# Attention weights for the weighing step of layer 0 kept in spare PSUM columns instead of SBUF

A Trainium2 kernel in raw Bass, reviewed for correctness before it was run.

## The reference

~~~python
import numpy as np
import jax
import jax.numpy as jnp
def _softmax(x, axis=-1):
    return jax.nn.softmax(x, axis=axis)
def _gelu(x):
    return jax.nn.gelu(x, approximate=True)
def _silu(x):
    return jax.nn.silu(x)
def _sigmoid(x):
    return jax.nn.sigmoid(x)
def _layernorm(x, axis=-1, eps=1e-05):
    m = jnp.mean(x, axis=axis, keepdims=True)
    v = jnp.var(x, axis=axis, keepdims=True)
    return (x - m) / jnp.sqrt(v + eps)
def _scatter_add(tgt, idx, src, axis=0):
    return tgt.at[idx].add(src)
def _segment_sum(src, seg, n):
    return jax.ops.segment_sum(src, seg, n)
kernel_name = 'mk_gnn_preln_d2_gnn_r64_608392'
def setup_inputs(seed: int=0):
    np.random.seed(seed)
    _w = jnp.asarray
    def _rec_inputs():
        import jax
        import jax.numpy as jnp
        _gk = jax.random.key(seed)
        x = -0.0005121 + 1.001 * jax.random.normal(jax.random.fold_in(_gk, 1), (100000, 64), jnp.float32)
        src = jax.random.randint(jax.random.fold_in(_gk, 2), (25000,), 0, 100000, jnp.int32)
        dst = jnp.minimum((100000 * jax.random.uniform(jax.random.fold_in(_gk, 3), (25000,)) ** 2.0).astype(jnp.int32), 99999)
        _o = jnp.argsort(dst, stable=True)
        src = src[_o]
        dst = dst[_o]
        edge_attr_3 = 0.000438201 + 0.99985 * jax.random.normal(jax.random.fold_in(_gk, 12), (25000, 3), jnp.float32)
        edge_weight = jax.random.uniform(jax.random.fold_in(_gk, 14), (25000,), jnp.float32, 0.0, 0.999999)
        return (x, src, dst, edge_attr_3, edge_weight)
    x, src, dst, edge_attr_3, edge_weight = _rec_inputs()
    def _L0_gnn_setup():
        import jax, jax.numpy as jnp
        import numpy as np
        N_NODES = 50000
        N_EDGES = 500000
        FEAT = 64
        HEADS = 4
        key = jax.random.key(seed)
        ks = jax.random.split(key, 8)
        x = jax.random.normal(ks[0], (N_NODES, FEAT), jnp.float32)
        edge_index = jax.random.randint(ks[1], (2, N_EDGES), 0, N_NODES)
        edge_vec = jax.random.normal(ks[2], (N_EDGES, 3), jnp.float32)
        edge_len = jax.random.uniform(ks[3], (N_EDGES,), jnp.float32)
        w_proj = jax.random.normal(ks[4], (HEADS, FEAT, FEAT), jnp.float32) / np.float32(np.sqrt(FEAT))
        xav = np.float32(np.sqrt(6.0 / (HEADS + FEAT)))
        radial_score = jax.random.uniform(ks[5], (HEADS, FEAT), jnp.float32, -xav, xav)
        tangential_score = jax.random.uniform(ks[6], (HEADS, FEAT), jnp.float32, -xav, xav)
        radial_distance_scale = jnp.array(1.0, jnp.float32)
        w_out = jax.random.normal(ks[7], (FEAT, FEAT), jnp.float32) / np.float32(np.sqrt(FEAT))
        return {'x': x, 'edge_index': edge_index, 'edge_vec': edge_vec, 'edge_len': edge_len, 'w_proj': w_proj, 'radial_score': radial_score, 'tangential_score': tangential_score, 'radial_distance_scale': radial_distance_scale, 'w_out': w_out}
    _L0_gnn_all = _L0_gnn_setup()
    _L0_gnn_in = {k: v for k, v in _L0_gnn_all.items() if k in ('w_proj', 'radial_score', 'tangential_score', 'radial_distance_scale', 'w_out')}
    del _L0_gnn_all
    def _L1_gnn_setup():
        import jax, jax.numpy as jnp
        import numpy as np
        N_NODES = 100000
        N_EDGES = 18750
        HID = 64
        N_LAYERS = 3
        GAMMA = -0.45
        ZETA = 1.05
        key = jax.random.key(seed)
        ks = jax.random.split(key, 8)
        s = 0.05
        return {'features': jax.random.normal(ks[0], (N_NODES, HID), jnp.float32), 'nb_W': jax.random.normal(ks[1], (N_LAYERS, HID, HID), jnp.float32) * s, 'nb_b': jnp.zeros((N_LAYERS, HID), jnp.float32), 'self_W': jax.random.normal(ks[2], (N_LAYERS, HID, HID), jnp.float32) * s, 'self_b': jnp.zeros((N_LAYERS, HID), jnp.float32), 'att1_W': jax.random.normal(ks[3], (N_LAYERS, 2 * HID, HID), jnp.float32) * s, 'att1_b': jnp.zeros((N_LAYERS, HID), jnp.float32), 'att2_W': jax.random.normal(ks[4], (N_LAYERS, HID, 1), jnp.float32) * s, 'att2_b': jnp.zeros((N_LAYERS, 1), jnp.float32), 'row': jax.random.randint(ks[5], (N_EDGES,), 0, N_NODES, jnp.int32), 'col': jax.random.randint(ks[6], (N_EDGES,), 0, N_NODES, jnp.int32)}
    _L1_gnn_all = _L1_gnn_setup()
    _L1_gnn_in = {k: v for k, v in _L1_gnn_all.items() if k in ('nb_W', 'nb_b', 'self_W', 'self_b', 'att1_W', 'att1_b', 'att2_W', 'att2_b')}
    del _L1_gnn_all
    return {'x': x, 'src': src, 'dst': dst, 'edge_attr_3': edge_attr_3, 'edge_weight': edge_weight, 'L0_gnn_w_proj': _L0_gnn_in['w_proj'], 'L0_gnn_radial_score': _L0_gnn_in['radial_score'], 'L0_gnn_tangential_score': _L0_gnn_in['tangential_score'], 'L0_gnn_radial_distance_scale': _L0_gnn_in['radial_distance_scale'], 'L0_gnn_w_out': _L0_gnn_in['w_out'], 'L1_gnn_nb_W': _L1_gnn_in['nb_W'], 'L1_gnn_nb_b': _L1_gnn_in['nb_b'], 'L1_gnn_self_W': _L1_gnn_in['self_W'], 'L1_gnn_self_b': _L1_gnn_in['self_b'], 'L1_gnn_att1_W': _L1_gnn_in['att1_W'], 'L1_gnn_att1_b': _L1_gnn_in['att1_b'], 'L1_gnn_att2_W': _L1_gnn_in['att2_W'], 'L1_gnn_att2_b': _L1_gnn_in['att2_b']}
def reference(x, src, dst, edge_attr_3, edge_weight, L0_gnn_w_proj, L0_gnn_radial_score, L0_gnn_tangential_score, L0_gnn_radial_distance_scale, L0_gnn_w_out, L1_gnn_nb_W, L1_gnn_nb_b, L1_gnn_self_W, L1_gnn_self_b, L1_gnn_att1_W, L1_gnn_att1_b, L1_gnn_att2_W, L1_gnn_att2_b):
    import jax
    import jax.numpy as jnp
    def _L0_gnn_ref(x, edge_index, edge_vec, edge_len, w_proj, radial_score, tangential_score, radial_distance_scale, w_out):
        import jax, jax.numpy as jnp
        import numpy as np
        N_NODES = 50000
        N_EDGES = 500000
        FEAT = 64
        HEADS = 4
        sender, receiver = (edge_index[0], edge_index[1])
        num_nodes = x.shape[0]
        proj = jnp.einsum('nf,hfg->nhg', x, w_proj)
        delta = proj[sender] - proj[receiver]
        radial_logits = jnp.einsum('ehf,hf->eh', delta, radial_score) - radial_distance_scale * edge_len[:, None]
        tangential_logits = jnp.einsum('ehf,hf->eh', delta, tangential_score)
        def seg_softmax_msg(logits):
            m = jax.ops.segment_max(logits, receiver, num_segments=num_nodes)
            e = jnp.exp(logits - m[receiver])
            s = jax.ops.segment_sum(e, receiver, num_segments=num_nodes)
            alpha = e / s[receiver]
            return jax.ops.segment_sum(alpha[:, :, None] * delta, receiver, num_segments=num_nodes)
        out = seg_softmax_msg(radial_logits) + seg_softmax_msg(tangential_logits)
        out = out.mean(axis=1)
        out = jnp.nan_to_num(out)
        return x + out @ w_out
    def _L1_gnn_ref(features, nb_W, nb_b, self_W, self_b, att1_W, att1_b, att2_W, att2_b, row, col):
        import jax, jax.numpy as jnp
        import numpy as np
        N_NODES = 100000
        N_EDGES = 18750
        HID = 64
        N_LAYERS = 3
        GAMMA = -0.45
        ZETA = 1.05
        n = features.shape[0]
        x = features
        out = features
        for l in range(N_LAYERS):
            f1 = jax.nn.relu(x[row] @ nb_W[l] + nb_b[l])
            f2 = jax.nn.relu(x[col] @ self_W[l] + self_b[l])
            h = jax.nn.relu(jnp.concatenate([f1, f2], axis=1) @ att1_W[l] + att1_b[l])
            log_alpha = (h @ att2_W[l] + att2_b[l])[:, 0]
            mask = jnp.clip(jax.nn.sigmoid(log_alpha) * (ZETA - GAMMA) + GAMMA, 0.0, 1.0)
            rowsum = jax.ops.segment_sum(mask, row, num_segments=n) + 1e-06
            d_inv_sqrt = jnp.clip(rowsum ** (-0.5), 0.0, 10.0)
            vals = mask * d_inv_sqrt[row] * d_inv_sqrt[col]
            x = jax.ops.segment_sum(vals[:, None] * x[col], row, num_segments=n)
            out = out + x
        return out
    edge_index = jnp.stack([src, dst])
    h = jnp.maximum(_layernorm(x, axis=-1), 0.0)
    x = x + _L0_gnn_ref(h, edge_index, edge_attr_3, edge_weight, L0_gnn_w_proj, L0_gnn_radial_score, L0_gnn_tangential_score, L0_gnn_radial_distance_scale, L0_gnn_w_out)
    h = jnp.maximum(_layernorm(x, axis=-1), 0.0)
    x = x + _L1_gnn_ref(h, L1_gnn_nb_W, L1_gnn_nb_b, L1_gnn_self_W, L1_gnn_self_b, L1_gnn_att1_W, L1_gnn_att1_b, L1_gnn_att2_W, L1_gnn_att2_b, src, dst)
    return x
_drawn_inputs = setup_inputs
def setup_inputs(seed=0):
    import zlib
    import numpy as np
    out = dict(_drawn_inputs(seed))
    spreads = {'L1_gnn_nb_b': (0.0, 0.8),
     'L1_gnn_self_b': (0.0, 0.8),
     'L1_gnn_att1_b': (0.0, 0.8),
     'L1_gnn_att2_b': (0.0, 0.311)}
    factors = {'edge_weight': 8.0,
     'L0_gnn_radial_score': 3.219,
     'L0_gnn_tangential_score': 3.19,
     'L1_gnn_self_W': 2.755}
    for name, (base, spread) in spreads.items():
        noise = np.random.default_rng([zlib.crc32(name.encode()), seed]).standard_normal(out[name].shape)
        drawn = base * np.exp(spread * noise) if base else spread * noise
        out[name] = jnp.asarray(drawn.astype(out[name].dtype))
    for name, factor in factors.items():
        out[name] = (out[name] * factor).astype(out[name].dtype)
    return out
~~~

## The kernel before

This version passed the check below.

Parts that the change does not touch are left out, as marked.

~~~python
from contextlib import ExitStack
import numpy as np
import concourse.bass as bass
from concourse import mybir
F32 = mybir.dt.float32
BF16 = mybir.dt.bfloat16
I32 = mybir.dt.int32
ALU = mybir.AluOpType
ACT = mybir.ActivationFunctionType
AX = mybir.AxisListType
ds = bass.ds
P = 128
N, F = 100000, 64
E = 25000
HEADS, LAYERS = 4, 3
H8 = 2 * HEADS
GAMMA, ZETA = -0.45, 1.05
LN_EPS = 1e-5
TE = 126
T = 200
HT = T // 2
SLOTS = T * TE
C = 4
NCH = T // C
RING = 5
DEEP = 12
LEAD = 8
FARS = 3
ROWF = 2 * F + H8
AHEAD = 4
PAIRS_IN = 16 * T // RING
SORT = 32768
SW = SORT // P
HALF = N // 2
COLS = 98
OFFSET = 1 << 23
FLIP = -2147483648 + 32767
NOWHERE = 2.0e6
FAR = 1.0e6
# ... lines 40 to 43 left out
FOUND = 37
def sought(c):
    return range(4 * c // 3, 4 * (c + 1) // 3)
NOROW = SL1 + 256
LOW = -1.0e38
HUGE = 3.4028234663852886e38
HC = 16
KC = 13
TS16 = HC * KC
SCAN = KC * TE
RW = 8
DCH = 96
DEPTH = 5
RUN_IDS = [[*range(DCH + 2)], [*range(49)], [*range(49, DCH + 2)]]
FETCHED = 24
def dense_of_step(c):
    return (2 * c - 1 if c else 0, 2 * c if 0 < c < NCH - 1 else None)
TAILP = (N - P * RW * DCH) // (2 * RW)
assert P * RW * DCH + 2 * RW * TAILP == N
def build(nc, a, out):
    ctx = ExitStack()
    with ctx:
        def sb(name, shape, dt=F32):
            return ctx.enter_context(nc.sbuf_tensor(name, shape, dt))
        def sem(name):
            return ctx.enter_context(nc.semaphore(name))
        def dram(name, shape, dt=F32):
            return nc.dram_tensor(name, shape, dt, kind="Internal").ap()
# ... lines 72 to 76 left out
        NTROW = 128 + TS16 * 128 + 128
# ... lines 78 to 96 left out
        KA, KB = b1[:, 0:512], b1[:, 512:1024]
        NI = b1[:, 1024:1536].bitcast(I32)
        NF = b1[:, 1536:2048]
        EI = b1[:, 2048:2560].bitcast(I32)
        T1t, T2t = b1[:, 2560:3072], b1[:, 3072:3584]
        SG = b1[:, 4352:4368]
        PI = b1[:, 4368:4369].bitcast(I32)
        PB = b1[:, 4369:4376].bitcast(I32)
        TR = b1[0:HT, 4400:4400 + 512].bitcast(I32)
# ... lines 106 to 110 left out
        ND = ndf[:, 0:254].rearrange("r (q j) -> r q j", j=127)
# ... lines 112 to 114 left out
        NE = b1[0:HT, 9080:9080 + 252].rearrange("r (q j) -> r q j", j=126)
        SM0 = b1[0:HT, 9400:9528].bitcast(BF16).rearrange("r (q j) -> r q j", j=128)
        NX = ndf[0:RB1, 254:512]
        NXr = b2[0:RB1, 2000:2258]
        EX, EXr = b2[0:RB1, 2300:2556], b2[0:RB1, 2600:2856]
        NP, EP = b2[0:RB1, 2900:3158], b2[0:RB1, 3200:3456]
        SC, SN = b2[0:RB1, 3500:3756], b2[0:RB1, 3800:4056]
        FULL = b2[0:RB1, 4060:4061]
        N48 = b2[0:RB1, 4061:4062]
        SMB = b2[0:RB1, 4100:4228].bitcast(BF16)
        PIX = [b2[0:RB1, 4300 + k * RB1:4300 + (k + 1) * RB1] for k in range(2)]
        PADT = b1[0:1, 9700:9700 + NTROW - 128 - T * 128]
        HM = b2[0:RB1, 8996:8998]
        T2 = b2[0:RB1, 9000:9256]
        EQ = [b2[0:RB1, 9300 + k * 256:9556 + k * 256] for k in range(2)]
        STEPM = b2[0:RB1, 9820:9820 + RB1]
# ... lines 131 to 136 left out
        G = sb("G", [P, 2, C, 2, F])
        XC = sb("XC", [P, 2, C, 2, F])
        SQ = sb("SQ", [P, 2, C, 2, F])
        VS = sb("VS", [P, 2, C, F])
        TS = sb("TS", [P, 2, C, F])
# ... lines 142 to 148 left out
        DSTC = b2[:, 10000:10000 + 2 * SW]
        EHR = b2[0:HT, 4500:4628].bitcast(BF16).rearrange("r (q j) -> r q j", j=128)
        PAY = b2[:, 4700:4700 + T].bitcast(I32)
        GR = regs[:, 0:DEEP * 8 * F].rearrange("p (r c d f) -> p r c d f", c=C, d=2, f=F)
        GE = [[regs[:, 6600 + (2 * k + h) * 256:6856 + (2 * k + h) * 256].bitcast(BF16) for h in range(2)] for k in range(2)]
        EIDS = [regs[:, 7624 + k * 256:7880 + k * 256].bitcast(BF16) for k in range(2)]
        SQH = [[regs[:, 8136 + (2 * k + h) * 256:8392 + (2 * k + h) * 256].bitcast(BF16) for h in range(2)] for k in range(2)]
        LT = regs[:, 9160:9160 + 588].bitcast(BF16).rearrange("p (h k j) -> p h k j", h=2, k=3)
        PICK0 = [regs[:, 9760 + k * COLS:9760 + (k + 1) * COLS] for k in range(2 * C)]
        SRCF = late[:, 2 * T:2 * T + 4 * C]
        hotb = sb("hotb", [P, 4])
        Zs = [t_[:, :, :, :, :].rearrange("p b c d f -> p (b c d f)").rearrange("p (c h f) -> p c h f", c=C, f=F) for t_ in (G, XC)]
        ZTs = [SQ[:, :, :, :, :].rearrange("p b c d f -> p (b c d f)"), den[:, 1024:2048]]
        LGP = regs[:, 9480:9480 + TS16 * H8]
        BT = den[:, 3200:3200 + TS16 * HEADS].rearrange("p (t h) -> p t h", h=HEADS)
        MB = [regs[0:F, k * 256:(k + 1) * 256].bitcast(BF16) for k in range(4)]
        GH = [den[0:F, 2048 + k * 512:2560 + k * 512] for k in range(2)]
        CARRY = [den[0:F, 4100 + k:4101 + k] for k in range(2)]
        EIDD = [regs[:, 2048 + k * 256:2304 + k * 256].bitcast(BF16) for k in range(2)]
        GED = [[regs[:, 4800 + (2 * k + h) * 256:5056 + (2 * k + h) * 256].bitcast(BF16) for h in range(2)] for k in range(2)]
        SQD = [regs[:, 8000 + h * 256:8256 + h * 256].bitcast(BF16) for h in range(2)]
        PICKD = [regs[:, 8520 + k * COLS:8520 + (k + 1) * COLS] for k in range(C)]
        LTD = regs[:, 11200:11200 + 2 * COLS].bitcast(BF16).rearrange("p (h k j) -> p h k j", h=2, k=2)
        EPH = late[0:RB1, 0:P].bitcast(BF16)
        EPI = late[0:RB1, P:P + 256].bitcast(I32)
        IDS = den[:, 0:SCAN + 2]
        SQn = den[:, 0:SCAN]
        SAME = regs[:, 0:SCAN + 1]
        NEG = regs[:, 3160:3160 + SCAN + 1]
        SL = regs[:, 6320:6320 + SCAN]
        SP_ = regs[:, 9480:9480 + SCAN]
# ... lines 180 to 186 left out
        SQR = [regs[0:RB1, 6400 + k * 512:6912 + k * 512] for k in range(2)]
        GEQ = [regs[0:RB1, 7424 + k * 256:7680 + k * 256].bitcast(BF16) for k in range(2)]
        PICKS = [regs[:, 7936 + k * 256:8192 + k * 256] for k in range(C)]
        RISE = regs[0:RB1, 8960:9345].bitcast(BF16)
        TAB = regs[:, 9500:9884].bitcast(BF16).rearrange("p (k j) -> p k j", k=3)
        LR = [[regs[:, 6400 + b * 768 + n_ * 256:6656 + b * 768 + n_ * 256].rearrange("p (k f) -> p k f", f=F) for n_ in range(3)] for b in range(2)]
# ... lines 193 to 196 left out
        QI = [regs[:, 11880 + k * T1:11880 + (k + 1) * T1].bitcast(I32) for k in range(3)]
        far_r = regs[:, 12468:12468 + T1]
        ER = regs[0:RB1, 12670:12798].bitcast(BF16).rearrange("r (q j) -> r q j", q=2)
        FT = [den[:, b * 256:(b + 1) * 256] for b in range(2)]
        F12 = [den[:, 512 + b * 512:1024 + b * 512] for b in range(2)]
        HH = [den[:, 1536 + b * 256:1792 + b * 256] for b in range(2)]
        RB = [XC[:, b, 0:2].rearrange("p c d f -> p (c d f)").bitcast(BF16) for b in range(2)]
        OH = [SQ[:, b, 0:2].rearrange("p c d f -> p (c d f)").bitcast(BF16) for b in range(2)]
        OFF = [SQ[:, b, 2:4].rearrange("p c d f -> p (c d f)").bitcast(BF16) for b in range(2)]
        PICK = [den[:, 1024 + k * 256:1280 + k * 256] for k in range(C)]
        Z = [den[:, 2048 + b * 256:2304 + b * 256].rearrange("p (k f) -> p k f", f=F) for b in range(2)]
        REST, QROW = den[0:RB1, 2816:3072], den[0:RB1, 3072:3328]
        MR, PF, PB_, MT, DEGR = [den[0:RB1, 2560 + k * 256:2816 + k * 256] for k in range(5)]
        B1, B2, CARF, CARB = [den[0:1, 3840 + k * 100:3840 + k * 100 + RB1] for k in range(4)]
        X2 = den[0:1, 4240:4242]
        SUM = [G[:, b, 0:2].rearrange("p c d f -> p (c d) f") for b in range(2)]
# ... lines 213 to 226 left out
        SWAP = sb("SWAP", [P, P])
        tiny_c = sb("tiny_c", [P, 1])
        wp4 = b2[:, 8600:8600 + HEADS * F].rearrange("p (h f) -> p h f", f=F)
        wm = sb("wm", [P, 2, F])
        rsT = sb("rsT", [F, H8])
# ... lines 232 to 240 left out
        bank = [ctx.enter_context(nc.psum_tensor(f"bank{i}", [P, 512], F32)) for i in range(8)]
# ... lines 242 to 246 left out
        def staged(n, stages):
            for i in range(n + max(lag for lag, _ in stages)):
                for lag, fn in stages:
                    if 0 <= i - lag < n:
# ... lines 251 to 261 left out
        def early(c):
            return isinstance(c, int) and c < 2
        def tiles(c, shift=0):
            return slice(c * C + shift, c * C + shift + C) if isinstance(c, int) else ds(c * C + shift, C)
        def one(c, k):
            return slice(c * C + k, c * C + k + 1) if isinstance(c, int) else ds(c * C + k, 1)
        def bc(ap, n):
            return ap.unsqueeze(len(ap.shape)).broadcast_to([*ap.shape, n])
        ctx.enter_context(nc.allow_non_contiguous_dma(reason="columns of flags, biases and ends of tiles"))
        block = ctx.enter_context(nc.Block())
        def dense_rows(ap, c):
# ... lines 273 to 277 left out
        RUN_A, RUN_B, RUN_C = [(name, ids) for name, ids in zip("abc", RUN_IDS)]
# ... lines 279 to 298 left out
        def run_first(v, tag, c):
# ... lines 300 to 302 left out
            if not by_row(tag, c):
                v.drain()
                ins = v.scalar_tensor_tensor(C_[0:n], bc(st[0:n, 0], F), -1.0 / F, X_[0:n], ALU.mult, ALU.add)
            ins.then_inc(signal(f"{name}_cen"), 1)
        def run_second(v, tag, c):
# ... lines 308 to 316 left out
        def run_third(v, tag, c):
            n, (X_, C_, _, st), (name, i) = run_parts(tag, c), run_buf(tag, c), lane(tag, c)
            v.wait_ge(signal(f"{name}_std"), i + 1)
            if not by_row(tag, c):
                v.reciprocal(st[0:n, 2], st[0:n, 2])
                v.drain()
                v.scalar_tensor_tensor(C_[0:n], C_[0:n], 0.0, bc(st[0:n, 2], F), ALU.max, ALU.mult)
                v.drain()
            v.tensor_tensor(X_[0:n], X_[0:n], C_[0:n], ALU.add).then_inc(signal(f"{name}_done"), 1)
# ... lines 326 to 409 left out
        def look_pe(pe, e):
            if e < NCH:
# ... lines 412 to 415 left out
                for k in range(C):
                    o_ = bank[4 + 2 * b + k // 2][:, (k % 2) * 2 * COLS:(k % 2 + 1) * 2 * COLS]
                    for h in range(2):
                        for part in range(2):
                            pe.matmul(o_, GE[b][h][:, k * P:(k + 1) * P], LT[:, h, part, :], start=(h + part == 0), stop=False)
                        ins = pe.matmul(o_[:, COLS:], GE[b][h][:, k * P:(k + 1) * P], LT[:, h, 2, COLS:], start=False, stop=(h == 1))
                ins.then_inc(signal("look_mm"), 1)
        def look_dve(v, e):
            if e < NCH:
                b, at_ = e % 2, (e % 4) * C
                v.wait_ge(signal("look_mm"), e + 1)
                row = lambda k, o: bank[4 + 2 * b + k // 2][:, (2 * (k % 2) + o) * COLS:(2 * (k % 2) + o + 1) * COLS]
                for k in range(C):
                    t = C * e + k
                    v.scalar_tensor_tensor(PICK0[k], steps[:, 0:COLS], col_e[:, t:t + 1], row(k, 0), ALU.is_equal, ALU.mult, accum_out=SRCF[:, at_ + k:at_ + k + 1])
                v.drain()
                v.tensor_copy(far0[:, C * e:C * e + C], SRCF[:, at_:at_ + C]).then_inc(signal("far0_ready"), 1)
                for k in range(C):
                    t = C * e + k
                    ins = v.scalar_tensor_tensor(PICK0[C + k], steps[:, 0:COLS], col_e[:, t:t + 1], row(k, 1), ALU.is_equal, ALU.mult, accum_out=wz[:, t, 0:1])
                ins.then_inc(signal("look_sel"), 1)
        def pairs_sp(sp):
# ... lines 438 to 446 left out
                look_sp(sp, c + AHEAD + 2)
                for d in range(2 * c - 2, 2 * c):
                    if 0 <= d < len(RUN_A[1]) - 1:
                        run_store(sp, RUN_A, x1_d, d)
                        if d + DEPTH - 1 < len(RUN_A[1]):
                            run_load(sp, RUN_A, a["x"], d + DEPTH - 1)
            run_store(sp, RUN_A, x1_d, len(RUN_A[1]) - 1)
            run_stored(sp, RUN_A)
        NORMS = {"g": 0, "h": NCH}
        def norm_first(v, tag, b, rows):
            v.tensor_reduce(stat[:, b, 0], rows, AX.X, ALU.add)
            v.drain()
            v.scalar_tensor_tensor(four(XC[:, b]), bc(stat[:, b, 0], F), -1.0 / F, rows, ALU.mult, ALU.add).then_inc(signal("norm_cen"), 1)
        def norm_second(v, tag, c, b):
            v.wait_ge(signal("norm_sq"), c + NORMS[tag] + 1)
            v.tensor_reduce(stat[:, b, 1], four(SQ[:, b]), AX.X, ALU.add).then_inc(signal("norm_var"), 1)
        def norm_third(v, tag, c, b):
            v.wait_ge(signal("norm_std"), c + NORMS[tag] + 1)
            v.reciprocal(stat[:, b, 2], stat[:, b, 2])
            v.drain()
            v.scalar_tensor_tensor(four(XC[:, b]), four(XC[:, b]), 0.0, bc(stat[:, b, 2], F), ALU.max, ALU.mult)
            v.drain()
        def norm_square(s_, tag, c, b):
            s_.wait_ge(signal("norm_cen"), c + NORMS[tag] + 1)
            s_.activation(SQ[:, b], XC[:, b], ACT.Square).then_inc(signal("norm_sq"), 1)
        def norm_root(s_, tag, c, b):
            s_.wait_ge(signal("norm_var"), c + NORMS[tag] + 1)
            s_.activation(stat[:, b, 2], stat[:, b, 1], ACT.Sqrt, bias=eps_c[:, :], scale=1.0 / F).then_inc(signal("norm_std"), 1)
        def own_need(c):
            return (16 * C) * (c // RING + 1)
        def far_need(c):
            return (16 * C) * (c // FARS + 1)
        def pairs(ap):
            return ap.rearrange("p c f -> p (c f)")
        def L0_sp(sp):
            for h in range(H8):
                rows = slice(h * HC, (h + 1) * HC)
                sp.dma_start(IDS[rows, 1:SCAN + 1].rearrange("c (k e) -> c k e", k=KC),
                             at(node_d, 128, [[KC * 128, HC], [128, KC], [1, TE]])).then_inc(signal("scan_ids"), 16)
                sp.dma_start(IDS[rows, 0:1], at(node_d, TE - 1, [[KC * 128, HC], [1, 1]])).then_inc(signal("scan_ids"), 16)
                sp.dma_start(IDS[rows, SCAN + 1:SCAN + 2], at(node_d, 128 + KC * 128, [[KC * 128, HC], [1, 1]])).then_inc(signal("scan_ids"), 16)
            for n_ in range(2):
                sp.wait_ge(signal("ends_up"), n_ + 1)
                sp.dma_start(crow[0:1, 0:640], ccol[:, 0:5]).then_inc(signal("ends_row"), 16)
                sp.wait_ge(signal("carry_row"), n_ + 1)
                sp.dma_start(ccol[:, 5:7], carr[0:1, 0:256]).then_inc(signal("carry_col"), 16)
            sp.wait_ge(signal("sm_alpha"), 1)
            def mask(c):
                if c >= 4:
                    sp.wait_ge(signal("n_scan"), c - 3)
                lo = 0 if c else 1
                sp.dma_start(MB[c % 4][:, lo:], same0_d[:, 512 * c + lo:512 * c + 512].broadcast_to([F, 512 - lo])).then_inc(signal(f"n_mask{c % 4}"), 16)
            for c in range(4):
                mask(c)
            sp.wait_ge(signal("tables_out"), 48)
            for e in range(2):
                seek_dst_sp(sp, e)
            for c in range(NCH):
                if 2 <= c < NCH - 2:
                    mask(c + 2)
                if c % 2 == 0:
                    seek_dst_sp(sp, c // 2 + 2)
        LOOKED = range(FETCHED, NC1)
        def seek_dst_sp(sp, e):
            if e < len(LOOKED):
                if e >= 2:
                    sp.wait_ge(signal("dl_hot"), e - 1)
                sp.dma_start(EIDD[e % 2], rowd_d[:, C * P * LOOKED[e]:C * P * (LOOKED[e] + 1)].broadcast_to([P, C * P])).then_inc(signal(f"q_in{e % 2}"), 16)
        def seek_dst_act(s_, e):
            b = e % 2
            s_.wait_ge(signal(f"q_in{b}"), 16 * (NCH // 2 + e // 2 + 1))
            if e >= 2:
                s_.wait_ge(signal("dl_mm"), e - 1)
            for h in range(2):
                s_.activation(SQD[h], EIDD[b], ACT.Square, bias=hotb[:, h:h + 1])
            s_.drain()
            for h in range(2):
                ins = s_.activation(GED[b][h], SQD[h], ACT.Relu, bias=hotb[:, 2:3], scale=-1.0)
            ins.then_inc(signal("dl_hot"), 1)
        def seek_dst_pe(pe, e):
            b = e % 2
            pe.wait_ge(signal("dl_hot"), e + 1)
            if e:
                pe.wait_ge(signal("dl_sel"), e)
            for k in range(C):
                for h in range(2):
                    for part in range(2):
                        ins = pe.matmul(bank[3][:, k * COLS:(k + 1) * COLS], GED[b][h][:, k * P:(k + 1) * P], LTD[:, h, part, :], start=(h + part == 0), stop=(h + part == 2))
            ins.then_inc(signal("dl_mm"), 1)
        def seek_dst_dve(v, e):
            v.wait_ge(signal("dl_mm"), e + 1)
            for k in range(C):
                u = C * LOOKED[e] + k
                ins = v.scalar_tensor_tensor(PICKD[k], steps[:, 0:COLS], VAL0[:, u:u + 1], bank[3][:, k * COLS:(k + 1) * COLS], ALU.is_equal, ALU.mult, accum_out=farf[:, u:u + 1])
            ins.then_inc(signal("dl_sel"), 1)
        def L0_pool(g, top):
            run_stored(g, RUN_A)
            for c in range(NCH):
                landed = signal(f"n_out{c % 4}")
                g.wait_ge(signal("n_rows"), c + 1)
                if c >= 4:
                    g.wait_ge(landed, 16 * C * (c // 4))
                for u in range(C * c, C * c + C):
                    g.indirect_dma_start(x1_d, bass.IndirectOffsetOnAxis(ap=scat_i[0][:, u:u + 1], axis=0), big2[:, u, :], None,
                                         bounds_check=top, oob_is_err=False).then_inc(landed, 16)
            for k in range(4):
                g.wait_ge(signal(f"n_out{k}"), 16 * C * len(range(k, NCH, 4)))
            g.sem_inc(signal("x1_fixed"), 1)
            g.wait_ge(signal("dst_looked"), 1)
        def segment_ends(v, data, op0, op1, first, mask):
            v.tensor_tensor_scan(SP_, mask[:, 0:SCAN], data, first, op0, op1)
            v.tensor_tensor_scan(SQn[:, ::-1], mask[:, 1:SCAN + 1][:, ::-1], data[:, ::-1], first, op0, op1)
            v.drain()
            v.tensor_copy(ccol[:, 0:1], SP_[:, SCAN - 1:SCAN])
            v.tensor_copy(ccol[:, 1:2], SQn[:, 0:1]).then_inc(signal("ends_up"), 1)
        def row_carry(v, n_, is_max):
            R = crow[0:1, 0:640].rearrange("o (q k) -> o q k", k=5)
            last, frst, lp, ln_, full = [R[:, :, k] for k in range(5)]
            m = 127
            A_, B_ = carr[0:1, 256:384], carr[0:1, 384:512]
            A2_, B2_ = carr[0:1, 512:640], carr[0:1, 640:768]
            O = carr[0:1, 0:256].rearrange("o (q k) -> o q k", k=2)
            first = LOW if is_max else 0.0
            v.wait_ge(signal("ends_row"), 16 * (n_ + 1))
            v.memset(O, first)
            v.tensor_tensor(A_[:, 0:m], lp[:, 1:128], full[:, 0:m], ALU.mult)
            v.tensor_tensor(A2_[:, 0:m], ln_[:, 0:m], full[:, 1:128], ALU.mult)
            if is_max:
# ... lines 575 to 580 left out
                v.tensor_tensor(B2_[:, 0:m], B2_[:, 0:m], frst[:, 1:128], ALU.add)
                op0, op1 = ALU.add, ALU.max
            else:
                v.tensor_tensor(B_[:, 0:m], lp[:, 1:128], last[:, 0:m], ALU.mult)
# ... lines 585 to 591 left out
        def L0_dve(v):
            def scored(c):
                v.wait_ge(signal("g_lg"), c + 1)
                v.tensor_tensor(LG[:, tiles(c), :].rearrange("p c (r h) -> p c r h", h=HEADS),
                                bank[2 + c % 2][:, 0:C * H8].rearrange("p (c r h) -> p c r h", c=C, h=HEADS),
                                bc(wz[:, tiles(c), :], HEADS), ALU.add).then_inc(signal("g_row"), 1)
            v.wait_ge(signal("nodes_out"), 16 * 4)
            v.wait_ge(signal("flags1"), 32)
# ... lines 600 to 603 left out
            for c in range(NCH):
# ... lines 605 to 618 left out
                    v.wait_ge(signal("g_copy"), c - 1)
                    v.wait_ge(signal("g_tp"), c - 1)
                v.tensor_tensor(VS[:, b], XC[:, b, :, 1, :], XC[:, b, :, 0, :], ALU.subtract).then_inc(signal("g_dl"), 1)
                v.tensor_tensor(big2[:, tiles(c), :], rows[:, :, 0, :], XC[:, b, :, 0, :], ALU.add).then_inc(signal("g_own"), 1)
                run_third(v, RUN_A, d0)
                look_dve(v, c + AHEAD)
                if c:
                    scored(c - 1)
                if before:
                    run_third(v, RUN_A, before)
                if d1:
                    run_first(v, RUN_A, d1)
            scored(NCH - 1)
            v.memset(LGP, 0.0)
            v.drain()
            last = HC - 1
            LPv = LGP.rearrange("p (k h c) -> p k h c", k=KC, h=H8)
            v.tensor_copy(LPv[:, :, :, 0:last], LG[:, 0:last * KC].rearrange("p (c k) h -> p k h c", c=last))
            v.tensor_copy(LPv[:, 0:T - last * KC, :, last], LG[:, last * KC:T])
            v.drain().then_inc(signal("sm_lg"), 1)
            v.wait_ge(signal("scan_ids"), 16 * 24)
            v.tensor_tensor(SAME, IDS[:, 1:SCAN + 2], IDS[:, 0:SCAN + 1], ALU.is_equal)
            v.tensor_tensor(ccol[:, 4:5], IDS[:, 1:2], IDS[:, SCAN:SCAN + 1], ALU.is_equal)
            v.drain()
            v.tensor_scalar(NEG, SAME, -1.0, -LOW, ALU.add, ALU.mult)
            v.tensor_copy(ccol[:, 2:3], SAME[:, 0:1])
            v.tensor_copy(ccol[:, 3:4], SAME[:, SCAN:SCAN + 1])
            v.drain()
            v.wait_ge(signal("sm_in"), 4)
            segment_ends(v, SL, ALU.add, ALU.max, LOW, NEG)
            row_carry(v, 0, True)
            v.tensor_tensor_scan(SP_, NEG[:, 0:SCAN], SL, ccol[:, 5:6], ALU.add, ALU.max)
            v.drain()
            v.tensor_tensor_scan(SQn[:, ::-1], NEG[:, 1:SCAN + 1][:, ::-1], SP_[:, ::-1], ccol[:, 6:7], ALU.add, ALU.max)
            v.drain()
            v.tensor_tensor(SL, SL, SQn, ALU.subtract).then_inc(signal("sm_sub"), 1)
            v.memset(BT, 0.0)
            v.wait_ge(signal("sm_exp"), 1)
            segment_ends(v, SL, ALU.mult, ALU.add, 0.0, SAME)
            row_carry(v, 1, False)
            v.tensor_tensor_scan(SP_, SAME[:, 0:SCAN], SL, ccol[:, 5:6], ALU.mult, ALU.add)
            v.tensor_tensor_scan(SQn[:, ::-1], SAME[:, 1:SCAN + 1][:, ::-1], SL[:, ::-1], ccol[:, 6:7], ALU.mult, ALU.add)
            v.drain()
            v.tensor_tensor(SP_, SP_, SQn, ALU.add)
            v.drain()
            v.tensor_tensor(SP_, SP_, SL, ALU.subtract)
            v.drain()
            v.reciprocal(SP_, SP_)
            v.memset(MB[0][:, 0:1], 0.0)
            v.drain()
            v.tensor_tensor(SL, SL, SP_, ALU.mult).then_inc(signal("sm_alpha"), 1)
            BTv = BT.rearrange("p (c k) h -> p k h c", c=HC)
            for q in range(4):
                n_ = min(4, KC - 4 * q)
                v.wait_ge(signal("sm_back"), q + 1)
                B = bank[4 + q % 2][0:TE, 0:n_ * P].rearrange("p (k r h c) -> p k r h c", r=2, h=HEADS, c=HC)
                for k in range(n_):
                    v.tensor_copy(BTv[0:TE, 4 * q + k], B[:, k, 0])
                v.drain()
                for k in range(n_):
                    ins = v.tensor_tensor(BTv[0:TE, 4 * q + k], BTv[0:TE, 4 * q + k], B[:, k, 1], ALU.add)
                ins.then_inc(signal("alpha_out"), 1)
            def weigh(c, b, j):
                if not early(c):
                    v.wait_ge(signal("m_tp"), 2 * (c - 1))
                v.tensor_tensor(Zs[b], big1[:, tiles(c), :].unsqueeze(2).broadcast_to([P, C, HEADS, F]),
                                bc(BT[:, tiles(c), :], F), ALU.mult).then_inc(signal("m_z"), 1)
            def scan(c):
                b = c % 2
                v.wait_ge(signal(f"n_mask{c % 4}"), 16 * (c // 4 + 1))
                v.wait_ge(signal("m_mm"), c + 1)
                v.tensor_tensor_scan(bank[4 + b][0:F, :], MB[c % 4], bank[4 + b][0:F, :], CARRY[1 - b] if c else 0.0, ALU.mult, ALU.add).then_inc(signal("n_scan"), 1)
                v.drain()
            def guard(c):
                b = c % 2
                if c >= 2:
                    v.wait_ge(signal("n_proj"), c - 1)
                RS = bank[4 + b][0:F, :]
                v.tensor_copy(CARRY[b], RS[:, 511:512])
                v.tensor_scalar(GH[b], RS, 0.0, HUGE, ALU.max, ALU.min)
                v.drain()
                v.tensor_scalar(RS, RS, 0.0, -HUGE, ALU.min, ALU.max)
                v.drain()
                v.tensor_tensor(GH[b], GH[b], RS, ALU.add).then_inc(signal("n_safe"), 1)
            def renew(c):
                v.wait_ge(signal("n_proj"), c + 1)
                v.tensor_tensor(big2[:, tiles(c), :], bank[6 + c % 2][:, 0:C * F].rearrange("p (c f) -> p c f", f=F), big2[:, tiles(c), :], ALU.add).then_inc(signal("n_rows"), 1)
            v.wait_ge(signal("g_copy"), NCH)
            weigh(0, 0, 0)
            for i in range(NCH + 4):
                if i + 1 < NCH:
                    weigh(i + 1, (i + 1) % 2, (i + 1) // 2)
                if 0 <= i - 2 < NCH:
                    scan(i - 2)
                    guard(i - 2)
                if 0 <= i - 4 < NCH:
                    renew(i - 4)
                if i >= 2 and i % 2 == 0 and i // 2 - 1 < len(LOOKED):
                    seek_dst_dve(v, i // 2 - 1)
            v.drain()
            lo = C * FETCHED
            v.tensor_copy(far_i[:, lo:], farf[:, lo:])
            v.drain().then_inc(signal("dst_looked"), 1)
        def L0_act(s_):
            s_.wait_ge(signal("scores_c"), 2)
            for e in range(AHEAD + 1):
                look_act(s_, e)
            for c in range(NCH):
                b = c % 2
                d0, d1 = dense_of_step(c)
                before = dense_of_step(c - 1)[1] if c else None
                norm_square(s_, "g", c, b)
                if before and not by_row(RUN_A, before):
                    run_root(s_, RUN_A, before)
                run_square(s_, RUN_A, d0)
                norm_root(s_, "g", c, b)
                run_root(s_, RUN_A, d0)
                if before and by_row(RUN_A, before):
                    run_root(s_, RUN_A, before)
                s_.wait_ge(signal("g_tp"), c + 1)
                if c >= 2:
                    s_.wait_ge(signal("g_lg"), c - 1)
                s_.activation(pairs(TS[:, b]), bank[b][:, 0:C * F], ACT.Copy).then_inc(signal("g_dt"), 1)
                s_.activation(big1[:, tiles(c), :], VS[:, b], ACT.Copy).then_inc(signal("g_copy"), 1)
                look_act(s_, c + AHEAD + 1)
                if d1:
                    run_square(s_, RUN_A, d1)
            SLk = SL.rearrange("q (k e) -> q k e", e=TE)
            for q in range(4):
# ... lines 748 to 762 left out
        def L0_pe(pe):
# ... lines 764 to 798 left out
            def turn_weighed(c):
                b = c % 2
                pe.wait_ge(signal("m_z"), c + 1)
                for q in range(2):
                    n_ = 2 * c + q
# ... lines 804 to 844 left out
        FORWARD, REVERSED = list(range(NC1)), list(range(NC1))[::-1]
# ... lines 846 to 939 left out
        def L1_dve(v):
# ... lines 941 to 985 left out
            for l in range(LAYERS):
                rowsum_dve(v, l)
                aggregate_dve(v, l)
                if l < 2:
                    v.wait_ge(signal("s_bt"), NC1 * (l + 1))
                    for i in range(NC1):
                        for c in REVERSED[2 * i:2 * i + 2]:
                            lo, hi = 2 * P * c, 2 * P * (c + 1)
                            v.drain()
                            v.tensor_tensor_scan(ownT[:, lo:hi][:, ::-1], sameB[:, lo + 1:hi + 1][:, ::-1], ownT[:, lo:hi][:, ::-1],
                                                 ownT[:, hi:hi + 1] if c < NC1 - 1 else 0.0, ALU.mult, ALU.max).then_inc(signal("h_own"), 1)
                        run_step(v, (RUN_B, RUN_C)[l], i)
                if l == 1:
# ... lines 999 to 1013 left out
        def place(v):
            S_, H_, D_, X_ = VAL0[:, :], VAL1[:, :], farf[:, :], far_r
# ... lines 1016 to 1056 left out
        def rowsum_dve(v, l):
            v.wait_ge(signal("r_sig"), l + 1)
            v.tensor_scalar(MT, MR, ZETA - GAMMA, GAMMA, ALU.mult, ALU.add)
            v.drain()
            v.tensor_scalar(MT, MT, 0.0, 1.0, ALU.max, ALU.min)
            v.drain()
            def both(i0, i1):
# ... lines 1064 to 1111 left out
        def aggregate_dve(v, l):
            def select(c):
# ... lines 1114 to 1123 left out
                v.drain()
                v.tensor_tensor(by_pair(Z[b]), by_pair(far[:, C * c:C * c + C, :]), bc(VAL1[:, C * c:C * c + C].rearrange("p (h q) -> p q h", h=2), F), ALU.mult).then_inc(signal("z_done"), 1)
            def scan(c):
                lo, hi = 2 * P * c, 2 * P * (c + 1)
# ... lines 1128 to 1305 left out
        def _(sp):
            sp.wait_ge(signal("pads_set"), 1)
            full, per = E // (2 * COLS), 2 * COLS
            halves = lambda t_: t_.rearrange("p (h j) -> p h j", j=P)[:, :, 0:COLS]
            for o, name in enumerate(("dst", "src", "edge_weight")):
                t_, landed = (NI[:, o * SW:(o + 1) * SW], "ids_in") if o < 2 else (w_e, "e_in")
                sp.dma_start(halves(t_)[0:full], a[name][0:full * per].rearrange("(p h j) -> p h j", h=2, j=COLS)).then_inc(signal(landed), 16)
                for h in range(2):
                    lo, hi = full * per + h * COLS, min(full * per + (h + 1) * COLS, E)
                    sp.dma_start(t_[full:full + 1, h * P:h * P + hi - lo], a[name][lo:hi].rearrange("(p j) -> p j", p=1)).then_inc(signal(landed), 16)
            sp.wait_ge(signal("pads_set"), 2)
            wi = signal("weights_in")
            wpj, wout = a["L0_gnn_w_proj"], a["L0_gnn_w_out"]
            for r in range(2):
# ... lines 1320 to 1325 left out
                sp.dma_start(bias2[half, :], a["L1_gnn_att1_b"].rearrange("l f -> f l"), allow_slow_non_contiguous=True).then_inc(wi, 16)
                sp.dma_start(rsT[:, r * HEADS:(r + 1) * HEADS], a[("L0_gnn_radial_score", "L0_gnn_tangential_score")[r]].rearrange("h f -> f h"), allow_slow_non_contiguous=True).then_inc(wi, 16)
            sp.dma_start(bias3[:, :], at(a["L1_gnn_att2_b"], 0, [[0, P], [1, LAYERS]])).then_inc(wi, 16)
            sp.dma_start(rscale[:, :], at(a["L0_gnn_radial_distance_scale"], 0, [[0, P], [1, 1]])).then_inc(wi, 16)
# ... lines 1330 to 1351 left out
        def _(v):
# ... lines 1353 to 1373 left out
            v.drain()
            v.tensor_tensor(KA, KA, KB, ALU.max)
            v.tensor_scalar(T2t.bitcast(I32), T1t, -1.0, None, ALU.add)
            v.drain()
# ... lines 1378 to 1397 left out
            def exchange(cur, oth, d):
# ... lines 1399 to 1401 left out
                v.tensor_tensor(y[:, :, 0, :], x[:, :, 0, :], x[:, :, 1, :], ALU.min)
                v.tensor_tensor(y[:, :, 1, :], x[:, :, 0, :], x[:, :, 1, :], ALU.max)
                return oth, cur
            turns = 0
# ... lines 1406 to 1435 left out
            v.drain().then_inc(signal("sorted"), 1)
            by_row_of = lambda t_: t_.rearrange("p (h j) -> p h j", j=P)[:, :, 0:COLS]
            srcs, wt, rest_s, rest_w = [by_row_of(t_) for t_ in (DSTC[:, SW:2 * SW], w_e, T1t[:, 0:SW], wr)]
            v.wait_ge(signal("e_in"), 16 * 3)
            v.wait_ge(signal("weights_in"), 16 * 16)
            v.tensor_scalar(DSTC, NF, float(N - 1), None, ALU.min)
            v.tensor_scalar(w_e, w_e, rscale[:, 0:1], -1.0, ALU.mult, ALU.mult)
            v.tensor_scalar(wm[:, :, :], wm[:, :, :], 1.0 / HEADS, None, ALU.mult)
            v.tensor_scalar(hotb[:, 0:1], PI, -2.0, None, ALU.mult)
            v.drain().then_inc(signal("floats_made"), 1)
            v.tensor_scalar(hotb[:, 1:2], hotb[:, 0:1], -1.0, None, ALU.add)
            v.tensor_copy(LT[:, :, 0, 0:COLS], srcs)
            v.tensor_copy(LT[:, :, 0, COLS:], wt)
            v.drain()
            v.tensor_tensor(rest_s, srcs, LT[:, :, 0, 0:COLS], ALU.subtract)
            v.tensor_tensor(rest_w, wt, LT[:, :, 0, COLS:], ALU.subtract)
            v.drain()
            v.tensor_copy(LT[:, :, 1, 0:COLS], rest_s)
            v.tensor_copy(LT[:, :, 1, COLS:], rest_w)
            v.drain()
            v.tensor_tensor(rest_w, rest_w, LT[:, :, 1, COLS:], ALU.subtract)
            v.drain()
            v.tensor_copy(LT[:, :, 2, COLS:], rest_w)
            v.drain().then_inc(signal("look_table"), 1)
            v.wait_ge(signal("keys_back"), 32)
# ... lines 1461 to 1585 left out
        def _(pe):
            pe.wait_ge(signal("iotas"), 1)
            pe.wait_ge(signal("weights_in"), 16 * 16)
            for h in range(HEADS):
                ins = pe.transpose(bank[6][0:F, h * P:(h + 1) * P], wp4[:, h, :], ident[:, :])
            ins.then_inc(signal("scores_t"), 1)
            pe.wait_ge(signal("scores_c"), 1)
            for h in range(H8):
                ins = pe.matmul(bank[7][:, h:h + 1], wT[:, (h % HEADS) * P:(h % HEADS + 1) * P], rsT[:, h:h + 1], start=True, stop=True)
            ins.then_inc(signal("scores_t"), 1)
            for turn in range(1, 8):
# ... lines 1597 to 1606 left out
            pe.wait_ge(signal("natural1"), 1)
            for o_, t_, r_ in ((bank[3][0:RB1, 0:258], NX, NXr), (bank[4][0:RB1, 0:256], EX, EXr)):
                pe.matmul(o_, PIX[0], t_, start=True, stop=False)
                ins = pe.matmul(o_, PIX[1], r_, start=False, stop=True)
            ins.then_inc(signal("natural1"), 1)
            pe.wait_ge(signal("decoded"), 1)
# ... lines 1613 to 1686 left out
_INS = ["x", "src", "dst", "edge_weight", "L0_gnn_w_proj", "L0_gnn_radial_score", "L0_gnn_tangential_score",
        "L0_gnn_radial_distance_scale", "L0_gnn_w_out", "L1_gnn_nb_W", "L1_gnn_nb_b", "L1_gnn_self_W",
        "L1_gnn_self_b", "L1_gnn_att1_W", "L1_gnn_att1_b", "L1_gnn_att2_W", "L1_gnn_att2_b"]
def kernel(**inputs):
# ... lines 1691 to 1694 left out
    for name in _INS:
# ... lines 1696 to 1699 left out
        a[name] = nc.dram_tensor("in_" + name, value.shape, mybir.dt.from_np(value.dtype), kind="ExternalInput").ap()
    out = nc.dram_tensor("out_0", (N, F), F32, kind="ExternalOutput").ap()
# ... lines 1702 to 1706 left out
~~~

## The change

The step that multiplies each edge's delta by its four head weights reads two SBUF tensors on the Vector engine, and so shares the second read interface with GpSimd while GpSimd issues the node scatters. The change copies the finished weights `BT` into unused columns of PSUM banks 6, 7 and 3, and `weigh` takes them from there, leaving one SBUF input. The 200 tiles are split at 64, 128 and 156. The last group reuses the columns of the first in bank 6 and is copied two chunks before it is needed.

~~~diff
--- before.py
+++ after.py
@@ -505,8 +505,17 @@
                 if 2 <= c < NCH - 2:
                     mask(c + 2)
                 if c % 2 == 0:
                     seek_dst_sp(sp, c // 2 + 2)
+        WB = [0, 64, 128, 156, T]
+        WAT = [bank[6][:, 256:512], bank[7][:, 256:512], bank[3][:, C * COLS:C * COLS + 112], bank[6][:, 256:432]]
+        def weights_up(v, i):
+            n = (WB[i + 1] - WB[i]) * HEADS
+            v.tensor_copy(WAT[i][:, 0:n], BT[:, WB[i]:WB[i + 1], :].rearrange("p t h -> p (t h)"))
+        def weights_of(c):
+            i = max(i for i in range(4) if WB[i] <= C * c)
+            o_ = (C * c - WB[i]) * HEADS
+            return WAT[i][:, o_:o_ + C * HEADS].rearrange("p (t h) -> p t h", h=HEADS)
         LOOKED = range(FETCHED, NC1)
         def seek_dst_sp(sp, e):
             if e < len(LOOKED):
                 if e >= 2:
@@ -677,13 +686,19 @@
                 v.drain()
                 for k in range(n_):
                     ins = v.tensor_tensor(BTv[0:TE, 4 * q + k], BTv[0:TE, 4 * q + k], B[:, k, 1], ALU.add)
                 ins.then_inc(signal("alpha_out"), 1)
+            v.drain()
+            for i in range(3):
+                weights_up(v, i)
+            v.drain()
             def weigh(c, b, j):
+                if c == WB[3] // C - 2:
+                    weights_up(v, 3)
                 if not early(c):
                     v.wait_ge(signal("m_tp"), 2 * (c - 1))
                 v.tensor_tensor(Zs[b], big1[:, tiles(c), :].unsqueeze(2).broadcast_to([P, C, HEADS, F]),
-                                bc(BT[:, tiles(c), :], F), ALU.mult).then_inc(signal("m_z"), 1)
+                                bc(weights_of(c), F), ALU.mult).then_inc(signal("m_z"), 1)
             def scan(c):
                 b = c % 2
                 v.wait_ge(signal(f"n_mask{c % 4}"), 16 * (c // 4 + 1))
                 v.wait_ge(signal("m_mm"), c + 1)
~~~

## The check

The check is the build for the chip, then a run in the instruction-level simulator with its race detector on. The run must end, and the outputs must be finite and agree with the reference within bounds. The ways it can end:

A. it passes
B. a data race: two accesses to the same memory (SBUF, PSUM or DRAM) that nothing orders, a PSUM bank conflict among them
C. a semaphore race: a wait that different increments can meet, or an increment or clear that is not ordered with a wait and can change what the wait sees
D. deadlock or hang: instructions wait on each other for ever, whether the build finds the cycle, the simulator stops, or the run times out
E. NaN or inf turns up in an output or on the way
F. wrong values: finite, but they differ from the reference by more than the check allows
G. a read of memory that was never written or still holds another tile's data, or an access out of bounds
H. the build refuses the kernel: no space, an operand or instruction that the hardware rules do not allow, or a check of the builder such as low-precision accumulation
I. the chip stops the program with an error

## The review, before the run

**Indices and sizes.** `WB` gives groups of 64, 64, 28 and 44 tiles, hence 256, 256, 112 and 176 columns. `WAT` has exactly those widths, and bank 3 ends at 392 + 112 = 504, within 512. All boundaries are multiples of `C`, so no chunk straddles two groups. Chunks 0–15 read bank 6, 16–31 bank 7, 32–38 bank 3 and 39–49 bank 6. Safe.

**Initialisation.** `v.memset(BT, 0.0)` covers rows 126 and 127, so the copies read no unwritten bytes. The `v.drain()` before the copies orders them after the last add into `BTv`, and the second drain orders them before `weigh(0)`. Safe.

**Late copy.** Group 3 is written at c = 37 over columns last read at c = 10. It is first read at c = 39, with the drains of `scan` and `guard` between. This is all on one engine. Safe.

**Operand rules.** The copies write 4-byte elements to PSUM. `weigh` has one PSUM input and one SBUF input, and the broadcast shape stays [P, C, HEADS, F]. Safe.

**Written bits.** PE matmuls with `start=True` in banks 3, 6 and 7 clear bits over the whole bank but leave data alone. The old `seek_dst_pe` already starts four groups in bank 3 before DVE reads them all, so such reads are accepted. Byte ranges are disjoint: the projection uses 0:256, as `renew` shows, and the lookup uses 0:392. Values should be right.

**Bank sharing, the doubtful place.** The Trainium skill's PSUM page says a TensorE write and a VectorE access to one bank and quadrant collide even at disjoint columns, so ordering must be by bank. In the code shown, each PSUM buffer of this phase had its own bank: 4/5 for the scan, 6/7 for projections, 3 for the lookup. Now DVE reads a bank that PE keeps writing.

Take the projection of chunk p into `bank[6 + p % 2]`. It becomes ready when `guard(p)` increments `n_safe`, in DVE trip i = p + 2. In that trip DVE goes on to `renew(p-2)`, and trip p + 3 opens with `weigh(p+4)`. The only wait there is `v.wait_ge(signal("m_tp"), 2 * (c - 1))`, which asks for the turns of chunks 0 to p + 2. It says nothing about projection p.

DVE first waits for projection p with `n_proj` ≥ p + 1, in `guard(p+2)` or `renew(p)` of trip p + 4. Both come after `weigh(p+4)` and `weigh(p+5)`. For p = 0, PE can write bank 6 columns 0:256 while `weigh(4)` reads columns 256 and up of bank 6. The same holds for even p while c stays below 16, for odd p with bank 7 from chunk 16, and again in bank 6 from chunk 39. The copy at c = 37 is a DVE write with the same exposure.

Bank 3 has the same shape. After `seek_dst_dve(e)` increments `dl_sel` in trip 2e + 2, PE may run `seek_dst_pe(e+1)`. `weigh(2e+4)` and `weigh(2e+5)` run before the next `dl_mm` wait, and they read bank 3 for chunks 32–38.

PE's loop is left out. Only an order that puts projection p before `turn_weighed(p+2)` would let the `m_tp` wait cover it. That would stall DVE on PE every trip, and the lag of 4 in `renew` argues against it. No new semaphore or wait was added, and PE's visible code is unchanged.

**Semaphores and progress.** The new copies increment nothing, `m_z` still rises once per chunk, and no wait was added. Deadlock and count errors look closed.

**Least trust:** `bc(weights_of(c), F)` reading bank 6 beside the projection matmuls. The remaining hope is that the detector compares bytes, or that PE's hidden order happens to cover it.

A 0.27, B 0.65, C 0.01, D 0.01, E 0.01, F 0.02, G 0.01, H 0.01, I 0.01.

Forecast: B.

## The result

The version failed with a data race.

~~~text
PsumBankConflict: PSUM bank conflict (core 0): PE WRITE(bank6) and the earlier DVE READ(bank6) both use PSUM bank 6, partitions 0-31, and nothing orders them: the earlier instruction is DVE instruction #1917 and engine PE is only synchronized with DVE instructions through #1916. Two engines may not access one 2048-byte PSUM bank within the same 32-partition quadrant at the same time, reads included and whether or not their bytes overlap (here partitions 0-127 on DVE and 0-127 on PE): the bank is one single-ported RAM per partition and the hardware does not arbitrate. On trn2 the NEFF runs to completion and NRT reports TRAINIUM_NC_ERROR_TYPE_PSUM_COLLISION (NRT_EXEC_COMPLETED_WITH_ERR, code 1004), a colliding read can return corrupted data and a colliding Activation or DVE write is mostly dropped; measured for every pairing of a PE write, an Activation read or write and a DVE read or write in one block, clean across quadrants and across banks. Order the two with a semaphore wait, or put them on different banks. (neuron-cc's scheduler fences such pairs, in a pass concourse does not run; Tile serializes the accesses to each PSUM bank.)
Prior Instruction I-5440 : DVE TensorTensor wait:S[m_tp]>=6 out=[dt.float32@G_set:[[1024, 128], [1, 1024]]] in=[dt.float32@big_set+2176:[[27200, 128], [136, 4], [0, 4], [1, 64]], dt.float32@bank6_set+320:[[512, 128], [1, 16], [0, 64]]] op=AluOpType.mult  update:S[m_z]++1
Current Instruction I-17764 :  PE Matmult wait:S[n_safe]>=1 out=[dt.float32@bank6_set:[[512, 128], [1, 64]]] in=[dt.float32@wo_set:[[128, 64], [1, 64]], dt.float32@den_set+2048:[[4800, 64], [1, 128]]] start_tensor_calc=True stop_tensor_calc=True tile_size=(64, 128) tile_position=(0, 0) 
~~~

## The repair

A later version passed the same check. Against the failing version:

~~~diff
--- before.py
+++ after.py
@@ -500,27 +500,21 @@
                 mask(c)
             sp.wait_ge(signal("tables_out"), 48)
             for e in range(2):
                 seek_dst_sp(sp, e)
             for c in range(NCH):
                 if 2 <= c < NCH - 2:
                     mask(c + 2)
                 if c % 2 == 0:
                     seek_dst_sp(sp, c // 2 + 2)
-        WB = [0, 64, 128, 156, T]
-        WAT = [bank[6][:, 256:512], bank[7][:, 256:512], bank[3][:, C * COLS:C * COLS + 112], bank[6][:, 256:432]]
-        def weights_up(v, i):
-            n = (WB[i + 1] - WB[i]) * HEADS
-            v.tensor_copy(WAT[i][:, 0:n], BT[:, WB[i]:WB[i + 1], :].rearrange("p t h -> p (t h)"))
-        def weights_of(c):
-            i = max(i for i in range(4) if WB[i] <= C * c)
-            o_ = (C * c - WB[i]) * HEADS
-            return WAT[i][:, o_:o_ + C * HEADS].rearrange("p (t h) -> p t h", h=HEADS)
+        WHELD = 16
+        WUP = [bank[7 - k][:, 256:512].rearrange("p (c x) -> p c x", x=C * HEADS) for k in range(2)]
+        BTc = den[:, 3200:3200 + TS16 * HEADS].rearrange("p (c k x) -> p c k x", k=2, x=C * HEADS)
         LOOKED = range(FETCHED, NC1)
         def seek_dst_sp(sp, e):
             if e < len(LOOKED):
                 if e >= 2:
                     sp.wait_ge(signal("dl_hot"), e - 1)
                 sp.dma_start(EIDD[e % 2], rowd_d[:, C * P * LOOKED[e]:C * P * (LOOKED[e] + 1)].broadcast_to([P, C * P])).then_inc(signal(f"q_in{e % 2}"), 16)
         def seek_dst_act(s_, e):
             b = e % 2
             s_.wait_ge(signal(f"q_in{b}"), 16 * (NCH // 2 + e // 2 + 1))
@@ -682,47 +676,50 @@
                 v.wait_ge(signal("sm_back"), q + 1)
                 B = bank[4 + q % 2][0:TE, 0:n_ * P].rearrange("p (k r h c) -> p k r h c", r=2, h=HEADS, c=HC)
                 for k in range(n_):
                     v.tensor_copy(BTv[0:TE, 4 * q + k], B[:, k, 0])
                 v.drain()
                 for k in range(n_):
                     ins = v.tensor_tensor(BTv[0:TE, 4 * q + k], BTv[0:TE, 4 * q + k], B[:, k, 1], ALU.add)
                 ins.then_inc(signal("alpha_out"), 1)
             v.drain()
-            for i in range(3):
-                weights_up(v, i)
-            v.drain()
             def weigh(c, b, j):
-                if c == WB[3] // C - 2:
-                    weights_up(v, 3)
+                if c >= 5:
+                    v.wait_ge(signal("n_proj"), c - 4)
+                if c in (0, 1, 2 * WHELD, 2 * WHELD + 1):
+                    lo = c // 2
+                    n = min(WHELD, NCH // 2 - lo)
+                    v.tensor_copy(WUP[c % 2][:, 0:n, :], BTc[:, lo:lo + n, c % 2, :])
+                    v.drain()
                 if not early(c):
                     v.wait_ge(signal("m_tp"), 2 * (c - 1))
                 v.tensor_tensor(Zs[b], big1[:, tiles(c), :].unsqueeze(2).broadcast_to([P, C, HEADS, F]),
-                                bc(weights_of(c), F), ALU.mult).then_inc(signal("m_z"), 1)
+                                bc(WUP[c % 2][:, c // 2 % WHELD, :].rearrange("p (t h) -> p t h", h=HEADS), F), ALU.mult).then_inc(signal("m_z"), 1)
             def scan(c):
                 b = c % 2
                 v.wait_ge(signal(f"n_mask{c % 4}"), 16 * (c // 4 + 1))
                 v.wait_ge(signal("m_mm"), c + 1)
                 v.tensor_tensor_scan(bank[4 + b][0:F, :], MB[c % 4], bank[4 + b][0:F, :], CARRY[1 - b] if c else 0.0, ALU.mult, ALU.add).then_inc(signal("n_scan"), 1)
                 v.drain()
             def guard(c):
                 b = c % 2
                 if c >= 2:
                     v.wait_ge(signal("n_proj"), c - 1)
                 RS = bank[4 + b][0:F, :]
                 v.tensor_copy(CARRY[b], RS[:, 511:512])
                 v.tensor_scalar(GH[b], RS, 0.0, HUGE, ALU.max, ALU.min)
                 v.drain()
                 v.tensor_scalar(RS, RS, 0.0, -HUGE, ALU.min, ALU.max)
                 v.drain()
                 v.tensor_tensor(GH[b], GH[b], RS, ALU.add).then_inc(signal("n_safe"), 1)
             def renew(c):
-                v.wait_ge(signal("n_proj"), c + 1)
+                if c + 5 >= NCH:
+                    v.wait_ge(signal("n_proj"), c + 1)
                 v.tensor_tensor(big2[:, tiles(c), :], bank[6 + c % 2][:, 0:C * F].rearrange("p (c f) -> p c f", f=F), big2[:, tiles(c), :], ALU.add).then_inc(signal("n_rows"), 1)
             v.wait_ge(signal("g_copy"), NCH)
             weigh(0, 0, 0)
             for i in range(NCH + 4):
                 if i + 1 < NCH:
                     weigh(i + 1, (i + 1) % 2, (i + 1) // 2)
                 if 0 <= i - 2 < NCH:
                     scan(i - 2)
                     guard(i - 2)
~~~

## Which parts matter

Each of these was run through the same check:

- only the part of the repair at lines 719 to 719 (from `v.wait_ge(signal("n_proj"), c + 1)`) of the failing version: failed with a data race, as before
- the repair without its part at lines 719 to 719 (from `v.wait_ge(signal("n_proj"), c + 1)`) of the failing version: passed the check

## Why

**The fault.** `WAT` puts the weights in columns 256 and up of banks 6 and 7, and behind the lookup in bank 3. PE writes new projections into columns 0:256 of banks 6 and 7 all through the same loop. The bytes are disjoint, but the bank is shared, and no wait orders the two engines by bank.

**The two instructions.** The DVE one waits for `m_tp` ≥ 6 = 2·(4 − 1). It reads `big_set+2176` = 16 tiles · 136 and `bank6_set+320` = 256 + 16·4. That is `weigh(4)`, which opens trip i = 3. The PE one waits for `n_safe` ≥ 1 and writes `bank6_set` with `wo_set`. That is projection 0.

**Order of events.** `guard(0)` raises `n_safe` to 1 in trip 2, so projection 0 is free to run from then on. DVE reaches `weigh(4)` afterwards. Its only wait concerns the turns of chunks 0 to 2. The first DVE wait for projection 0 is `n_proj` ≥ 1 in trip 4, in `guard(2)` or `renew(0)`. In the other direction, PE has seen DVE only through #1916, the instruction just before #1917. So neither engine waits for the other.

**In general.** `weigh(c)` runs in trip c − 1, when `n_safe` has released projections 0 to c − 4. Through `n_proj`, DVE has waited only for 0 to c − 6, in trip c − 2. Projections c − 5 and c − 4 are both open by these waits, one in bank 6 and one in bank 7. For c ≥ 5 these waits make neither of those two banks safe; PE's order, which might cover one of the two projections, is left out.

**What the repair does.** Two changes work together.
- `WUP` gives even chunks bank 7 and odd chunks bank 6. `weigh(c)` then reads the bank that projection c − 4 does not write.
- `v.wait_ge(signal("n_proj"), c - 4)` for `c >= 5` closes projection c − 5, which does write the bank being read.

The next projection into that bank is c − 3. It needs the `n_safe` of `guard(c-3)`, which DVE issues after `weigh(c)` in the same trip. For c = 4 only projection 0 is released. It writes bank 6 while `weigh(4)` reads bank 7, so no wait is needed.

The later copies, at c = 32 and 33, stand behind the same wait. Bank 3 no longer holds weights; the lookup still uses it. This orders the accesses; it does not hide them from the checker.

By this count each half alone is too little. Without the wait, `weigh(5)` in bank 6 meets projection 0. Without the parity split, `weigh(4)` still meets it. Neither half was run alone.

**What has nothing to do with it.** The change in `renew`, which keeps its wait only for `c + 5 >= NCH`, failed alone as before. The repair without it passed. It drops a redundant wait: `guard(c+2)`, earlier in the same trip, waits for `n_proj` ≥ c + 1 already in the failing version, and in the repair `weigh(c+5)` does so too. `WHELD` and `BTc` serve the parity layout described above.

**Not settled.** PE's loop is left out, so why it was synchronized exactly through #1916 is not shown. The run stopped at bank 6. By the waits shown, the same exposure is open in bank 3 and in the copy at c = 37; PE's order might close it, and neither was reached.

## On a chip

Yes, it can do harm there. By the Trainium skill's PSUM page, a PE write and a VectorE access to one bank and quadrant at the same time collide even at disjoint columns: the run ends with status 1004, and the colliding reads, here the weights, mostly come back wrong. Whether projection 0 and `weigh(4)` really overlap in time on a chip is not shown.

## The review in hindsight

The review was right, and its example was the very pair that the tool reported: "For p = 0, PE can write bank 6 columns 0:256 while `weigh(4)` reads columns 256 and up of bank 6."

The deciding step was to judge the shared banks by bank and not by columns, and then to list every DVE wait between the release of projection p and its use. `m_tp` counts turns, and it covers projection p only if PE's order puts that projection before the turns waited for. The first `n_proj` wait for p comes in trip p + 4, after `weigh(p+4)` and `weigh(p+5)`. By this count, that second chunk is also why the repair has a wait besides the parity split.

The review kept 0.27 for a pass on two doubts. One was that the detector might compare bytes, and the tool's message rejects that. The other was PE's order, which is left out above. Its bank 3 argument is sound as counted, but the run stopped before it could be tested.

## What to carry to other kernels

When data moves into spare columns of a PSUM bank, list every other engine that touches that bank during the data's whole life; disjoint columns are no protection within a quadrant. For each access, count which of the other engine's writes are already released and which have been waited for, and treat the difference as in flight. If several are in flight across alternating banks, choosing one bank avoids the writes to the other bank and no more; check that a wait orders the rest, and that writes not yet released wait for the access.
